# A change to a kernel

A Trainium2 kernel in raw Bass. Each change is traced through the code before it is run; then its result is given, and at the end why.

## The inputs

From the reference program:

~~~python
kernel_name = 'mk_adaln_d2_jaxref_r8_3477c4'
~~~

The reference program's inputs, by name, type and shape:

~~~text
L0_attn_x: float32 [8, 512, 128]
L0_attn_Wq: float32 [128, 128]
L0_attn_bq: float32 [128]
L0_attn_Wk: float32 [128, 128]
L0_attn_bk: float32 [128]
L0_attn_Wv: float32 [128, 128]
L0_attn_bv: float32 [128]
L0_attn_Wo: float32 [128, 128]
L0_attn_bo: float32 [128]
L0_attn_conv_w: float32 [8, 1, 3]
L0_attn_conv_b: float32 [8]
L0_ffn_g1: float32 [128]
L0_ffn_be1: float32 [128]
L0_ffn_mix_w: float32 [128, 128]
L0_ffn_mix_b: float32 [128]
L0_ffn_g2: float32 [128]
L0_ffn_be2: float32 [128]
L0_ffn_router_w: float32 [128, 8]
L0_ffn_w1: float32 [8, 128, 512]
L0_ffn_b1: float32 [8, 512]
L0_ffn_w2: float32 [8, 512, 128]
L0_ffn_b2: float32 [8, 128]
L0_c: float32 [8, 128]
L0_wmod: float32 [128, 768]
L1_attn_in_proj_w: float32 [512, 128]
L1_attn_conv_w: float32 [256, 1, 4]
L1_attn_conv_b: float32 [256]
L1_attn_x_proj_w: float32 [288, 256]
L1_attn_dt_proj_w: float32 [256, 256]
L1_attn_dt_proj_b: float32 [256]
L1_attn_A_log: float32 [256, 16]
L1_attn_D: float32 [256]
L1_attn_out_proj_w: float32 [128, 256]
L1_ffn_router_w: float32 [128, 8]
L1_ffn_router_b: float32 [8]
L1_ffn_w_c_fc: float32 [8, 128, 512]
L1_ffn_b_c_fc: float32 [8, 1, 512]
L1_ffn_w_gate: float32 [8, 128, 512]
L1_ffn_b_gate: float32 [8, 1, 512]
L1_ffn_w_c_proj: float32 [8, 512, 128]
L1_ffn_b_c_proj: float32 [8, 1, 128]
L1_c: float32 [8, 128]
L1_wmod: float32 [128, 768]
~~~

## The kernel

This version passes the check below. Parts that the changes do not touch are left out, as marked.

~~~python
from contextlib import ExitStack
import numpy as np
import concourse.bass as bass
from concourse import mybir
from concourse.alu_op_type import AluOpType as ALU
F32, BF16, F16, I32, U32 = mybir.dt.float32, mybir.dt.bfloat16, mybir.dt.float16, mybir.dt.int32, mybir.dt.uint32
ACT = mybir.ActivationFunctionType
AX = mybir.AxisListType
B, S, D = 8, 512, 128
P = 128
NT = S // P
HEADS, HD = 8, 16
TOPK = int(S * 0.2)
# ... lines 14 to 23 left out
LN_EPS = 1e-5
BIG = 1e30
Q_PART = (0, 0, 0, 1, 1, 1, 2, 2)
K_PART = (0, 1, 2, 0, 1, 2, 0, 1)
# ... lines 28 to 37 stand in the diff
MIDDLE = (WIN_LO + WIN_HI) / 2.0
FULL = (TOPK + 7) // 8
class Signal:
    def __init__(self, sem, per, unit, lag, fresh):
        self.sem, self.per, self.unit, self.lag = sem, per, unit, lag
        self.when, self.fresh = [], fresh
    def up(self, ins):
        ins.then_inc(self.sem, self.unit)
        self.fresh.append(self)
        return ins
    def at(self, b, i=0):
        assert b * self.per + i >= 0
        return self.sem, (b * self.per + i + 1) * self.unit
# ... lines 51 to 53 left out
    def all(self, b):
        return self.at(b, self.per - 1)
# ... lines 56 to 58 left out
    def up(self, ins):
        ins.then_inc(self.sem, 1)
        self.n += 1
        return self.n
    def settle(self):
        self.eng.wait_ge(self.sem, self.n)
# ... lines 65 to 67 left out
def emit(nc, ctx, A, out):
    sb = lambda name, shape, dt=F32: ctx.enter_context(nc.sbuf_tensor(name, shape, dt))
    ps = lambda name, shape, dt=F32: ctx.enter_context(nc.psum_tensor(name, shape, dt))
# ... lines 71 to 73 left out
    def sig(name, per=1, unit=1, lag=None):
        one = Signal(sem(name), per, unit, lag or (0.1 if unit == 1 else 2.8), fresh)
        signals[one.sem.name] = one
        return one
    od, oa = Own(dve, sem("dve")), Own(act, sem("act"))
    s_rare = sem("rare")
# ... lines 80 to 82 left out
    fold = sb("fold", [P, 32])
    zero_bf = sb("zero_bf", [P, S], BF16)
    iota_rev = sb("iota_rev", [P, NT, E])
    halfs = sb("halfs", [P, TILES])
    minus_big = sb("minus_big", [P, P], BF16)
    ones_col = sb("ones_col", [P, 1])
# ... lines 89 to 101 left out
    wts = {n: sb("w_" + n, shape) for n, shape in EARLY + LATER}
# ... lines 103 to 131 left out
    class Space:
        def __init__(self, name, norms):
            self.nrm = sb(name + "_nrm", [P, NT, D])
            self.stats = sb(name + "_stats", [P, NT, 6]); self.mv = sb(name + "_mv", [P, NT, 2])
            self.rstd = sb(name + "_rstd", [P, NT]); self.vpe = sb(name + "_vpe", [P, NT])
            self.hT = sb(name + "_hT", [P, S])
# ... lines 138 to 140 left out
            self.var, self.rooted = sig(name + "_var", norms), sig(name + "_rooted", norms)
            self.normal, self.turned = sig(name + "_normal", norms * NT), sig(name + "_turned", norms)
            self.normed = sig(name + "_normed", norms)
    att, rest = Space("att", 1), Space("rest", 5)
# ... lines 145 to 151 stand in the diff
    parts, parts2 = both_parts[:, 0], both_parts[:, 1]
    ctx_ = both_parts[:].rearrange("p a b t -> p (a b t)").bitcast(F32)[:, 0:2 * S].rearrange("p (a t) -> p a t", a=2)
    qk = sb("qk", [P, 2, HEADS, S], BF16)
    qs, ks = qk[:, 0], qk[:, 1]
    Vp = sb("Vp", [P, NT, HEADS, 32])
    Qpad = sb("Qpad", [P, NT, HEADS, 4, HD], BF16)
    gsum = sb("gsum", [P, S])
    wmask = sb("wmask", [P, TILES, S], BF16)
    zs = [z16[:].rearrange("p i t -> p (i t)").bitcast(F32)[:, n * S:(n + 1) * S] for n in range(6)]
# ... lines 161 to 170 stand in the diff
    mx, nmx, rsum, rrec = (sb(n, [P, NT, HEADS]) for n in ("mx", "nmx", "rsum", "rrec"))
    rexp = sb("rexp", [P, HEADS, 32]); och = sb("och", [P, 2, P])
    k_ps, q_ps, v_ps, kt, qt = sig("k_ps"), sig("q_ps"), sig("v_ps"), sig("kt"), sig("qt")
# ... lines 174 to 183 stand in the diff
    scored, emph, expd = sig("scored", TILES), sig("emph", TILES), sig("expd", TILES)
    pturned, carried, mixed = sig("pturned", TILES), sig("carried", TILES), sig("mixed", TILES)
    shared, shareT, chosen, divided = sig("shared", NT), sig("shareT", NT), sig("chosen", NT), sig("divided", NT)
    proj_ps, projected, outT, attended = sig("proj_ps"), sig("projected"), sig("outT"), sig("attended")
# ... lines 188 to 197 left out
    at_f = sb("at_f", [P, PICKS, E]); beyond = sb("beyond", [P, PICKS], I32)
# ... lines 199 to 211 left out
    rowsB = rest.hT[0:NS]
# ... lines 213 to 230 left out
    def sp_setup():
# ... lines 232 to 234 left out
        xin[0].up(sp.dma_start(xr[0][:], A["x"][0].rearrange("(j p) d -> p j d", p=P)))
# ... lines 236 to 244 left out
    def pool_setup():
        built.up(pool.memset(ident[:], 0.0)); pool.wait_ge(*built.at(0, 0))
        built.up(pool.affine_select(out=ident[:], in_=ident[:], compare_op=ALU.not_equal, fill=1.0, base=0,
                                    pattern=[[-1, P]], channel_multiplier=1))
# ... lines 249 to 251 left out
        built.up(pool.affine_select(out=ob, in_=ob, compare_op=ALU.is_ge, fill=0.0, base=0,
                                    pattern=[[-HD, HEADS], [0, HD]], channel_multiplier=1)); pool.wait_ge(*built.at(0, 4))
        built.up(pool.affine_select(out=ob, in_=ob, compare_op=ALU.is_ge, fill=0.0, base=HD - 1,
                                    pattern=[[HD, HEADS], [0, HD]], channel_multiplier=-1))
        built.up(pool.memset(zero_bf[:], 0.0))
        built.up(pool.memset(ones_col[:], 1.0))
        built.up(pool.memset(minus_big[:], 0.0)); pool.wait_ge(*built.at(0, 8))
        built.up(pool.affine_select(out=minus_big[:], in_=minus_big[:], compare_op=ALU.not_equal, fill=-BIG, base=0,
                                    pattern=[[-1, P]], channel_multiplier=1))
        built.up(pool.memset(fold[:], 0.0)); pool.wait_ge(*built.at(0, 10))
        ff = fold[:].rearrange("p (h d) -> p h d", d=HD)
# ... lines 263 to 269 left out
        built.up(pool.affine_select(out=upto[:], in_=upto[:], compare_op=ALU.is_ge, fill=0.0, base=0,
# ... lines 271 to 284 left out
    def pe_setup():
        pe.wait_ge(*loaded.all(0))
        pe.wait_ge(*siluc.at(0, 0))
        for l in range(2):
            for j in range(6):
                mm = pe.matmul(att.bank[l][:, j * B:(j + 1) * B], wmod[:, l, j * P:(j + 1) * P], wts["cT"][:, l, :], start=True, stop=True)
            modp.up(mm)
        bop.up(pe.matmul(att.bank[3][:, 0:1], wts["Wo"][:], wts["bv"][:], start=True, stop=True))
    def dve_setup():
        for n in range(8 * FULL):
            cleared.up(dve.memset(places[:, n:n + 1], float(n + 1)))
        for e in range(E):
            cleared.up(dve.memset(iota_rev[:, :, e:e + 1], float(E - e)))
            cleared.up(dve.memset(base[:, :, e:e + 1], float(CAP * e - 1)))
        for tz in (Vp, Qpad, pool_pad, xpad[0], xpad[1], rexp, cmid):
# ... lines 300 to 303 left out
        for l in range(2):
            dve.wait_ge(*modp.at(0, l))
            od.up(dve.tensor_copy(modT[l][:], att.bank[l][:, 0:6 * B].rearrange("p (j b) -> p b j", b=B))); od.settle()
# ... lines 307 to 309 left out
            od.up(dve.tensor_scalar(sgn[:], modT[l][:], 0.0, 2.0, ALU.is_ge, ALU.mult)); od.settle()
            od.up(dve.tensor_scalar(sgn[:], sgn[:], 1.0, None, ALU.subtract)); od.settle()
# ... lines 312 to 317 left out
        od.up(dve.tensor_tensor(bo2[:], att.bank[3][:, 0:1], wts["bo"][:], ALU.add)); od.settle()
# ... lines 319 to 321 left out
    def dve_late():
        gbs.up(dve.tensor_scalar(gbh[:], modT[1][:, :, 5], 0.5, None, ALU.mult))
        dve.wait_ge(*turnedP.at(0))
        gbs.up(dve.tensor_tensor(gbb[:], modT[1][:, :, 5:6].broadcast_to([P, B, E]),
                                 rest.bank[0][:, 0:E].rearrange("p (a e) -> p a e", a=1).broadcast_to([P, B, E]), ALU.mult))
# ... lines 327 to 331 left out
    def pe_norm(w, b, k):
        for j in range(NT):
            yield w.normal.at(b, k * NT + j)
            pe.wait_ge(*w.normal.at(b, k * NT + j))
            mm = pe.transpose(in_tiles(w.bank[0])[:, j, :], w.nrm[:, j, :], ident[:])
        w.turned.up(mm)
        yield 1.32
    def act_norm(w, b, k, scale, shift, dst):
        yield w.turned.at(b, k)
        act.wait_ge(*w.turned.at(b, k))
        w.normed.up(act.activation(dst[:], w.bank[0][:], ACT.Identity, bias=shift, scale=scale))
        yield 0.81
    def dve_norm(w, b, k, src):
        for j in range(NT):
            od.up(dve.bn_stats(w.stats[:, j, :], src[:, j, :]))
            yield 0.26
        od.settle()
        for j in range(NT):
            od.up(dve.bn_aggr(w.mv[:, j, :], w.stats[:, j, :]))
            yield 0.13
        od.settle()
        w.var.up(dve.tensor_scalar(w.vpe[:], w.mv[:, :, 1], LN_EPS, None, ALU.add))
        yield 0.21
        yield w.rooted.at(b, k)
        dve.wait_ge(*w.rooted.at(b, k))
        for j in range(NT):
            w.normal.up(dve.tensor_scalar(w.nrm[:, j, :], src[:, j, :], w.mv[:, j, 0:1], w.rstd[:, j:j + 1],
                                          ALU.subtract, ALU.mult))
            yield 0.36
    def pool_norm(w, b, k):
        yield w.var.at(b, k)
        pool.wait_ge(*w.var.at(b, k))
        w.rooted.up(pool.tensor_tensor(w.rstd[:], w.vpe[:], halfs[:, 0:NT], ALU.pow))
        yield 1.06
    def dve_split(src, dst, res, last):
        od.up(dve.tensor_copy(dst[:, 0, :], src)); od.settle()
        od.up(dve.tensor_tensor(res, src, dst[:, 0, :], ALU.subtract)); od.settle()
        od.up(dve.tensor_copy(dst[:, 1, :], res)); od.settle()
        last.up(dve.tensor_tensor(dst[:, 2, :], res, dst[:, 1, :], ALU.subtract))
# ... lines 371 to 382 left out
    def sp_stack(b):
# ... lines 384 to 402 left out
        yield below.all(b)
        sp.wait_ge(*below.all(b))
        yield from sp_stack_k()
    def pe_prepare(b):
        bk = att.bank
        yield from pe_norm(att, b, 0)
        yield att.normed.at(b)
# ... lines 410 to 415 stand in the diff
            mm = pe.matmul(bk[2][:, j * P:(j + 1) * P], att.hT[:, j * P:(j + 1) * P], wts["Wv"][:], start=True, stop=True)
        v_ps.up(mm)
        yield 1.32
        yield centred.at(b)
        pe.wait_ge(*centred.at(b))
        for j in range(NT):
            mm = pe.transpose(in_tiles(bk[0])[:, j, :], in_tiles(att.c[1])[:, j, :], ident[:])
# ... lines 423 to 426 left out
        for j in range(NT):
            mm = pe.matmul(bk[3][:, 0:P], att.nrm[:, j, :], att.nrm[:, j, :], start=j == 0, stop=j == NT - 1)
# ... lines 429 to 443 left out
        for j in range(NT):
            mm = pe.matmul(bk[3][:, 0:TILES].rearrange("p (h j) -> p h j", j=NT)[:, :, j], att.c[0][:, j * P:(j + 1) * P], heads,
# ... lines 446 to 450 left out
    def act_prepare(b):
        bk, mod = att.bank, modT[0][:, b]
        yield from act_norm(att, b, 0, mod[:, 1:2], mod[:, 0:1], att.hT)
        yield k_ps.at(b)
        act.wait_ge(*k_ps.at(b))
        kt.up(act.activation(KT[:], bk[0][:], ACT.Identity, bias=wts["bk"][:]))
# ... lines 457 to 459 left out
        qt.up(act.activation(QT[:], bk[1][:], ACT.Identity, bias=wts["bq"][:], scale=SCALE))
        yield 0.73
        yield kturned.at(b)
        act.wait_ge(*kturned.at(b))
# ... lines 464 to 479 stand in the diff
        yield 0.72
        od.up(dve.tensor_scalar(km[:], km[:], -1.0 / S, None, ALU.mult)); od.settle()
        yield 0.19
        centred.up(dve.tensor_scalar(c1[:], KT[:], km[:], None, ALU.add))
# ... lines 484 to 511 left out
        lens.up(dve.tensor_scalar(row_ms[:], bk[3][:, 0:TILES], (S * W_LO) ** 2 / S, 2.0 ** -40, ALU.mult, ALU.max))
# ... lines 513 to 516 left out
        qres = c0[:].rearrange("p (j h d) -> p j h d", j=NT, d=HD)
        for j in range(NT):
            od.up(dve.tensor_copy(Qpad[:, j, :, 0], qrow[:, j]))
            yield 0.26
        od.settle()
        for j in range(NT):
            qread.up(dve.tensor_tensor(qres[:, j], qrow[:, j], Qpad[:, j, :, 0], ALU.subtract))
            yield 0.26
        yield qread.all(b)
        dve.wait_ge(*qread.all(b))
        od.settle()
        for j in range(NT):
            od.up(dve.tensor_copy(Qpad[:, j, :, 1], qres[:, j]))
# ... lines 530 to 596 stand in the diff
            od.up(dve.tensor_scalar(over, c, WIN_HI + 0.5, None, ALU.is_gt))
            yield 0.26
            od.up(dve.tensor_scalar(under, c, WIN_LO - 0.5, None, ALU.is_lt))
            yield 0.22
            od.settle()
            if last:
# ... lines 603 to 611 stand in the diff
                yield 0.22
                od.up(dve.tensor_tensor(v["tn"], v["tn"], t, ALU.add)); od.settle()
# ... lines 614 to 626 stand in the diff
            od.up(dve.copy_predicated(t, over, v["tn"])); od.settle()
# ... lines 628 to 668 stand in the diff
        if g:
            yield folded.at(b, g - 1)
            act.wait_ge(*folded.at(b, g - 1))
        summed.up(act.activation(gsum[:], sums[:], ACT.Copy))
        yield 0.64
    def dve_rare(ins, n):
# ... lines 675 to 731 stand in the diff
                            n = dve_rare(dve.match_replace(general[:], best[u][:, 8 * r:8 * r + 8], general[:], -BIG), n)
# ... lines 733 to 743 stand in the diff
            if lo <= i - 1 < hi:
                yield masked.at(b, i - 1)
                pool.wait_ge(*masked.at(b, i - 1))
                weighed.up(pool.tensor_scalar(wmask[:, i - 1, :], wmask[:, i - 1, :], W_HI - W_LO, W_LO, ALU.mult, ALU.add))
                yield 0.67
    def dve_guess(b):
        for w, n, v in ((lo_tc, 0, -30.0), (lo_tc, 1, float(S)), (hi_tc, 0, 30.0), (hi_tc, 1, 0.0)):
            od.up(dve.memset(w[:, n, :], v))
        aim.up(dve.memset(tc[:, 0, :], GUESS))
        yield 0.3
    def pe_rescale(b):
        yield pooled.at(b)
        pe.wait_ge(*pooled.at(b))
        pool_ps.up(pe.matmul(att.bank[0][:], ones_block[:], att.c[0][:], start=True, stop=True))
        yield 1.09
    def act_rescale(b):
        yield pool_ps.at(b)
        act.wait_ge(*pool_ps.at(b))
        padded.up(act.activation(pool_pad[:, 1:S + 1], att.bank[0][:], ACT.Copy))
        yield 0.64
    def dve_rescale(b):
        c0, c1, c2 = att.c
        cw = wts["attn_cw"]
        for g in range(GROUPS):
            yield keyed.at(b, g)
            dve.wait_ge(*keyed.at(b, g))
# ... lines 770 to 782 left out
        od.up(dve.tensor_tensor(c1[:], KT[:], c2[:], ALU.mult)); od.settle()
# ... lines 784 to 786 left out
    lbank, tbank, obank = att.bank[0:2], att.bank[2], att.bank[3]
# ... lines 788 to 797 left out
    def pe_softmax(b):
        yield stacked.at(b, 13)
        pe.wait_ge(*stacked.at(b, 13))
        for i in range(TILES + 4):
            if i < TILES:
# ... lines 803 to 808 left out
            if 0 <= i - 3 < TILES:
# ... lines 810 to 821 left out
            if 0 <= i - 1 < TILES:
# ... lines 823 to 834 left out
    def act_softmax(b):
        for i in range(TILES + 4):
            if 0 <= i - 1 < TILES:
# ... lines 838 to 841 left out
                oa.up(act.activation(nmx[:, j, h:h + 1], mx[:, j, h:h + 1], ACT.Copy, scale=-1.0)); oa.settle()
# ... lines 843 to 846 left out
                expd.up(act.activation(prob[u], tsc[u], ACT.Exp, bias=nmx[:, j, h:h + 1], accum_out=rsum[:, j, h:h + 1]))
                yield 0.88
            if 0 <= i - 2 < TILES:
# ... lines 850 to 855 left out
                carried.up(act.activation(pT[n % 2], in_tiles(tbank), ACT.Copy))
                yield 0.53
    def dve_softmax(b):
        for i in range(TILES + 4):
            if i < TILES:
# ... lines 861 to 866 left out
                emph.up(dve.tensor_tensor_reduce(tsc[u], lbank[u][:], wmask[:, h * NT + j, :], 1.0 / W_LO, -BIG, ALU.mult,
                                                 ALU.max, mx[:, j, h:h + 1]))
                yield 0.74
            if i >= 3 and (i - 3) % HEADS == HEADS - 1:
# ... lines 871 to 876 left out
                od.up(dve.reciprocal(rrec[:, j], rsum[:, j])); od.settle()
                yield 0.23
                shared.up(dve.tensor_copy(rexp[:, :, 0:HD], rrec[:, j].rearrange("p (h a) -> p h a", a=1).broadcast_to([P, HEADS, HD])))
# ... lines 880 to 891 left out
    def pe_project(b):
        bk = att.bank
# ... lines 894 to 901 left out
        for j in range(NT):
            mm = pe.transpose(in_tiles(bk[1])[:, j, :], in_tiles(att.c[0])[:, j, :], ident[:])
        outT.up(mm)
        yield 1.32
    def act_project(b):
        yield proj_ps.at(b)
        act.wait_ge(*proj_ps.at(b))
        projected.up(act.activation(att.c[0][:], att.bank[0][:], ACT.Identity, bias=gbo[:, b:b + 1], scale=modT[0][:, b, 2:3]))
        yield 0.82
    def dve_project(b):
        yield outT.at(b)
        dve.wait_ge(*outT.at(b))
        attended.up(dve.tensor_tensor(xr[b % 3][:], xr[b % 3][:], in_tiles(att.bank[1]), ALU.add))
# ... lines 915 to 924 left out
    def dve_add(b, n):
        yield turned_back.at(b, 2 + n)
        dve.wait_ge(*turned_back.at(b, 2 + n))
        added.up(dve.tensor_tensor(xr[b % 3][:], xr[b % 3][:], in_tiles(rest.bank[1]), ALU.add))
        yield 0.72
    def dve_split_stacked(src, last):
        od.up(dve.tensor_copy(cpart[:], src)); od.settle()
        od.up(dve.tensor_tensor(cres[:], src, cpart[:], ALU.subtract)); od.settle()
        od.up(dve.tensor_copy(cmid[:], cres[:])); od.settle()
        od.up(dve.tensor_copy(cpart[32:64], cmid[32:64]))
        last.up(dve.tensor_tensor(cpart[64:96], cres[64:96], cmid[64:96], ALU.subtract))
# ... lines 936 to 939 left out
    def bcast(v):
        return v[:].rearrange("p (j a) -> p j a", a=1).broadcast_to([P, NT, E])
    def dve_first_max(src, oh, vmax, scratch):
        od.up(dve.tensor_reduce(vmax[:], src[:], AX.X, ALU.max)); od.settle()
        od.up(dve.tensor_tensor(scratch[:], src[:], bcast(vmax), ALU.is_equal)); od.settle()
        od.up(dve.tensor_tensor(scratch[:], scratch[:], iota_rev[:], ALU.mult)); od.settle()
        od.up(dve.tensor_reduce(sv["m"][:], scratch[:], AX.X, ALU.max)); od.settle()
        od.up(dve.tensor_tensor(oh[:], scratch[:], bcast(sv["m"]), ALU.is_equal)); od.settle()
    def pe_router(name):
        for j in range(NT):
            mm = pe.matmul(rest.bank[2][:, j * E:(j + 1) * E], rest.hT[:, j * P:(j + 1) * P], wts[name][:], start=True, stop=True)
# ... lines 951 to 998 left out
    def dve_mixture0(b):
        bk, (c0, c1, c2) = rest.bank, rest.c
        yield attended.at(b)
        dve.wait_ge(*attended.at(b))
# ... lines 1003 to 1202 left out
        softe.up(act.activation(e, e, ACT.Exp, scale=-1.0))
# ... lines 1204 to 1406 left out
        for n, bank in enumerate((bk[0], bk[1], bk[3])):
# ... lines 1408 to 1419 left out
        for n, bank in enumerate((bk[0], bk[1], bk[3])):
# ... lines 1421 to 1425 left out
    def dve_mixture1(b):
# ... lines 1427 to 1430 left out
        yield from dve_norm(rest, b, 4, xr[b % 3])
        yield lg_ps.at(b, 1)
        dve.wait_ge(*lg_ps.at(b, 1))
        od.up(dve.tensor_tensor(sm["lg"][:], logits, wts["router1_b"][:].rearrange("p (a e) -> p a e", a=1).broadcast_to([P, NT, E]), ALU.add)); od.settle()
# ... lines 1435 to 1443 left out
        expl.up(dve.tensor_tensor(sv["s"][:], sv["v2"][:], sv["v1"][:], ALU.subtract))
# ... lines 1445 to 1447 left out
        at = bk[1][:, 0:PICKS * E].rearrange("p (m e) -> p m e", e=E)
        od.up(dve.scalar_tensor_tensor(at_f[:], at, float(CAP), oh12[:], ALU.is_gt, ALU.mult)); od.settle()
        yield 0.25
        with nc.allow_low_precision(reason="whole numbers"):
            od.up(dve.tensor_reduce(beyond[:], at_f[:], AX.X, ALU.add)); od.settle()
            yield 0.27
        od.up(dve.scalar_tensor_tensor(at_f[:], at, float(CAP), base[:], ALU.min, ALU.add)); od.settle()
# ... lines 1455 to 1457 left out
        with nc.allow_low_precision(reason="whole numbers"):
            routed.up(dve.tensor_reduce(slot[:], at_f[:], AX.X, ALU.add))
# ... lines 1460 to 1464 left out
        routed.up(dve.copy_predicated(goes[:], beyond[:], spare[:]))
# ... lines 1466 to 1470 left out
        od.up(dve.reciprocal(sv["p1"][:], sv["s"][:])); od.settle()
# ... lines 1472 to 1474 left out
    def pool_mixture1(b):
        yield from pool_norm(rest, b, 4)
# ... lines 1477 to 1481 left out
        for m in range(PICKS):
            sent_in.up(pool.indirect_dma_start(slots, bass.IndirectOffsetOnAxis(ap=goes[:, m:m + 1], axis=0),
                                               rest.nrm[:, m % NT, :], None))
# ... lines 1485 to 1532 left out
    def act_experts1(b):
# ... lines 1534 to 1536 left out
        for n in range(STEPS1):
            if n < n_all:
# ... lines 1539 to 1543 left out
                kept1.up(act.activation(hid[n % 2], bk[n % 2][:, 0:CAP], ACT.Identity, bias=wts["bfcT"][:, n:n + 1]))
                yield 0.36
            if n >= 4 and (n - 4) % FC == 0 and (n - 4) // FC < E:
# ... lines 1547 to 1552 left out
                tanhs.up(act.activation(acts[e % 2], prods[e % 2], ACT.Tanh, scale=0.5))
                yield 0.62
            if n >= 8 and (n - 8) % FC == 0 and (n - 8) // FC < E:
# ... lines 1556 to 1558 left out
                resd.up(act.activation(resT[:, e * CAP:(e + 1) * CAP], bk[2 + e % 2][:, 0:CAP], ACT.Identity,
                                       bias=gbb[:, b, e:e + 1], scale=gbh[:, b:b + 1]))
                yield 0.38
        for n in range(3):
# ... lines 1563 to 1565 left out
            if n < 2:
                res_rows.up(act.activation(rowsS[:, 4 * n:4 * n + 4, :], in_tiles(bk[n]), ACT.Copy))
                yield 0.62
            else:
                oa.up(act.activation(rowsS[:, 8, :], bk[n][:, 0:P], ACT.Copy))
                yield 0.32
                res_rows.up(act.activation(rowsS[0:SLOTS - 9 * P, 9, :], bk[n][0:SLOTS - 9 * P, P:2 * P], ACT.Copy))
# ... lines 1573 to 1592 left out
    def dve_finish(b):
        yield fetched.all(b)
        dve.wait_ge(*fetched.all(b))
        x = xr[b % 3]
# ... lines 1597 to 1609 left out
    def sp_finish(b):
# ... lines 1611 to 1616 left out
        sent.up(sp.dma_start(out[b].rearrange("(j p) d -> p j d", p=P), xr[b % 3][:]))
        yield 0.45
    def sp_rows():
        for b in range(1, B):
# ... lines 1621 to 1623 left out
            xin[b % 3].up(sp.dma_start(xr[b % 3][:], A["x"][b].rearrange("(j p) d -> p j d", p=P)))
# ... lines 1625 to 1641 left out
    every = range(B)
    def pe_attention():
        for b in every:
            yield from pe_prepare(b)
            yield from pe_rescale(b)
            yield from pe_softmax(b)
            yield from pe_project(b)
# ... lines 1649 to 1656 stand in the diff
    def dve_attention():
# ... lines 1658 to 1668 stand in the diff
    def sp_attention():
        for b in every:
            yield from sp_stack(b)
    def pe_refills():
        for b in every:
            yield stacked.at(b, 10)
# ... lines 1675 to 1698 stand in the diff
                yield from pool_choice(b, g)
    def pe_rest():
        yield late.all(0)
        pe.wait_ge(*late.all(0))
# ... lines 1703 to 1706 left out
        for b in every:
# ... lines 1708 to 1713 left out
    def act_rest():
        yield late.all(0)
        act.wait_ge(*late.all(0))
        for b in every:
# ... lines 1718 to 1723 left out
    def dve_rest():
# ... lines 1725 to 1729 left out
        for b in every:
# ... lines 1731 to 1736 left out
    def pool_rest():
        pool_one_hots()
        yield 20.0
        for b in every:
            for k in range(3):
                yield from pool_norm(rest, b, k)
# ... lines 1743 to 1746 left out
    def dve_finishes():
        for b in every:
            yield from dve_finish(b)
    def pool_finishes():
        for b in every:
            yield from pool_finish(b)
    def sp_finishes():
        for b in every:
            yield from sp_finish(b)
    def sp_rest():
        for b in every:
            yield from sp_mamba(b)
            yield from sp_mixture1(b)
    def weave(chains, beside):
# ... lines 1761 to 1771 left out
        while heads:
            best = None
            for t, ready in heads.items():
# ... lines 1775 to 1781 left out
                if best is None or start < best[0] - NEAR or (start < best[0] + NEAR and behind < best[1]):
                    best = start, behind, t
            start, _, t = best
# ... lines 1785 to 1788 left out
            elif isinstance(said, float):
# ... lines 1790 to 1798 left out
    NEAR = 0.3
    sp_setup(); pool_setup(); act_setup(); pe_setup(); dve_setup()
    for eng in (pe, act, dve, pool, sp):
        started(eng)
# ... lines 1803 to 1809 stand in the diff
def kernel(**inputs):
    import concourse.bacc as bacc
    from concourse.bass_utils import run_bass_kernel_spmd
    a = {k: np.asarray(v) for k, v in inputs.items()}
    col = lambda v: np.ascontiguousarray(v.reshape(P, 1))
    chunks = lambda v, n: np.ascontiguousarray(v.reshape(n, P, *v.shape[1:]).swapaxes(0, 1))
# ... lines 1816 to 1842 left out
    data = {k: np.ascontiguousarray(v) for k, v in data.items()}
    nc = bacc.Bacc("TRN2", target_bir_lowering=False, num_devices=1)
    aps = {k: nc.dram_tensor("in_" + k, v.shape, mybir.dt.from_np(v.dtype), kind="ExternalInput").ap() for k, v in data.items()}
# ... lines 1846 to 1848 left out
    r = run_bass_kernel_spmd(nc, [{"in_" + k: v for k, v in data.items()}], core_ids=[0])
    return r.results[0]["out"]
~~~

## The check

Each version is built for the chip and then run in the instruction-level simulator with its race detector on. The run must end, and the outputs must be finite and agree with the reference within bounds. A version can fail by a data race, a semaphore race, a deadlock, NaN or inf, wrong values, a read of memory that it has not written, or a refusal by the build. The simulator fills memory that was never written with NaN and refuses most reads of bytes that still belong to an earlier tile.

## Change 1, to the kernel above

~~~diff
--- before.py
+++ after.py
@@ -28,10 +28,9 @@
 TILES = NT * HEADS
 GROUPS = 4
 GT = TILES // GROUPS
-HALVES = 2
-HT = TILES // HALVES
+ZT = TILES // 2
 GUESS = 0.87
-SIGNS = (4, 7, 7, 7, 0)
+SIGNS = (8, 14, 14, 14, 0)
 SLOPE = 1.0 / 143.0
 ROUNDS = len(SIGNS)
 WIN_LO, WIN_HI = TOPK - 8, TOPK - 1
@@ -145,7 +144,7 @@
     in_tiles = lambda t: t[:].rearrange("p (a b) -> p a b", b=P)
     xr = [sb(f"xr{i}", [P, NT, D]) for i in range(3)]
     xin, sent = [sig(f"xin{i}", 1, 16) for i in range(3)], sig("sent", 1, 16)
-    z16 = sb("z16", [P, HT, S], F16)
+    z16 = sb("z16", [P, ZT, S], F16)
     wmod = z16[:].rearrange("p i t -> p (i t)").bitcast(F32)[:, 0:12 * P].rearrange("p (l n) -> p l n", l=2)
     QT = sb("QT", [P, S]); KT = sb("KT", [P, S])
     both_parts = sb("both_parts", [P, 2, 3, S], BF16)
@@ -161,10 +160,17 @@
     prob, tsc, pT = zs[0:2], zs[2:4], [t.rearrange("p (a b) -> p a b", b=P) for t in zs[4:6]]
     best = [sb(f"best{u}", [P, 8 * FULL]) for u in range(2)]; pick = sb("pick", [P, 8 * FULL])
     general = att.c[0]
+    lent = [both_parts[:].rearrange("p a b t -> p (a b t)"), att.nrm[:].rearrange("p j d -> p (j d)"), att.hT[:], gsum[:],
+            att.c[1][:], att.c[0][:]]
+    z_at = [z16[:, i, :] for i in range(ZT)]
+    for t in lent:
+        t = t.bitcast(F16)
+        z_at += [t[:, n:n + S] for n in range(0, t.shape[1], S)]
+    assert len(z_at) == TILES
     tc, lo_tc, hi_tc, d_tc = (sb(n, [P, 2, TILES]) for n in ("tc", "lo_tc", "hi_tc", "d_tc"))
     g_ = {n: sb("g_" + n, [P, TILES]) for n in ("tn", "r", "rank", "v", "bad")}
     gi = {n: sb("gi_" + n, [P, 1, TILES], I32) for n in ("over", "under")}
-    flagf = sb("flagf", [1, HALVES, HT + 1]); flag = sb("flag", [1, HALVES, HT + 1], I32)
+    flagf = sb("flagf", [1, TILES + 1]); flag = sb("flag", [1, TILES + 1], I32)
     row_ms, row_scale = sb("row_ms", [P, TILES]), sb("row_scale", [P, TILES])
     km = sb("km", [P, 1]); gram = sb("gram", [P, P])
     pool_pad = sb("pool_pad", [P, S + 2])
@@ -174,10 +180,10 @@
     centred, kturned, krows, gram_ps, gramd = sig("centred"), sig("kturned"), sig("krows"), sig("gram_ps"), sig("gramd")
     qturned, gq_ps, qgq, len_ps, lens, roots = sig("qturned"), sig("gq_ps"), sig("qgq"), sig("len_ps"), sig("lens"), sig("roots")
     splitted, bounced, stacked = sig("splitted", 3), sig("bounced", 9, 16, 3.5), sig("stacked", 14, 16, 6.0)
-    qread = sig("qread", NT)
+    qread, qcut = sig("qread", NT), sig("qcut", NT)
     raw, zed = sig("raw", TILES), sig("zed", TILES)
-    aim, signed, counted = sig("aim", 1 + HALVES * (ROUNDS - 1)), sig("signed", HALVES * sum(SIGNS)), sig("counted", HALVES)
-    tallied, ranked = sig("tallied", HALVES), sig("ranked", HALVES)
+    aim, signed, counted = sig("aim", ROUNDS), sig("signed", sum(SIGNS)), sig("counted")
+    tallied, ranked = sig("tallied"), sig("ranked")
     below, masked, weighed, gathered = sig("below", TILES), sig("masked", TILES), sig("weighed", TILES), sig("gathered", TILES)
     summed, folded, keyed = sig("summed", GROUPS), sig("folded", GROUPS), sig("keyed", GROUPS)
     pooled, pool_ps, padded = sig("pooled"), sig("pool_ps"), sig("padded")
@@ -410,6 +416,9 @@
         pe.wait_ge(*att.normed.at(b))
         k_ps.up(pe.matmul(bk[0][:], wts["Wk"][:], att.hT[:], start=True, stop=True))
         yield 1.09
+        if b:
+            yield attended.at(b - 1)
+            pe.wait_ge(*attended.at(b - 1))
         q_ps.up(pe.matmul(bk[1][:], wts["Wq"][:], att.hT[:], start=True, stop=True))
         yield 1.09
         for j in range(NT):
@@ -464,16 +473,19 @@
         krows.up(act.activation(att.nrm[:], in_tiles(bk[0]), ACT.Copy))
         yield 0.63
     def pool_prepare(b):
-        yield from pool_norm(att, b, 0)
         yield lens.at(b)
         pool.wait_ge(*lens.at(b))
         roots.up(pool.tensor_tensor(row_scale[:], row_ms[:], halfs[:], ALU.pow))
         yield 1.20
+    def dve_rows(b):
+        yield xin[b % 3].at(b // 3)
+        dve.wait_ge(*xin[b % 3].at(b // 3))
+        if b:
+            yield counted.at(b - 1)
+            dve.wait_ge(*counted.at(b - 1))
+        yield from dve_norm(att, b, 0, xr[b % 3])
     def dve_prepare(b):
         bk, (c0, c1, c2) = att.bank, att.c
-        yield xin[b % 3].at(b // 3)
-        dve.wait_ge(*xin[b % 3].at(b // 3))
-        yield from dve_norm(att, b, 0, xr[b % 3])
         yield kt.at(b)
         dve.wait_ge(*kt.at(b))
         od.up(dve.tensor_reduce(km[:], KT[:], AX.X, ALU.add)); od.settle()
@@ -530,67 +542,63 @@
             yield 0.20
         od.settle()
         for j in range(NT):
-            od.up(dve.tensor_tensor(Qpad[:, j, :, 2], qres[:, j], Qpad[:, j, :, 1], ALU.subtract))
+            qcut.up(dve.tensor_tensor(Qpad[:, j, :, 2], qres[:, j], Qpad[:, j, :, 1], ALU.subtract))
             yield 0.27
     def pe_raw(i, bank, stop):
         j, h = i % NT, i // NT
         return pe.matmul(bank[:], qs[:, h, j * P:(j + 1) * P], ks[:, h, :], start=True, stop=stop)
-    def pe_refill(b, g):
-        for i in range(g * HT, (g + 1) * HT):
-            if i:
-                yield zed.at(b, i - 1)
-                pe.wait_ge(*zed.at(b, i - 1))
-            raw.up(pe_raw(i, att.bank[0], True))
+    def pe_refill(b):
+        for i in range(TILES):
+            if i >= 3:
+                yield zed.at(b, i - 3)
+                pe.wait_ge(*zed.at(b, i - 3))
+            raw.up(pe_raw(i, att.bank[i % 3], True))
             yield 0.40
-    def act_refill(b, g):
+    def act_refill(b):
         yield roots.at(b)
         act.wait_ge(*roots.at(b))
-        if g:
-            yield ranked.at(b, g - 1)
-            act.wait_ge(*ranked.at(b, g - 1))
-        for i in range(g * HT, (g + 1) * HT):
+        for i in range(TILES):
+            if i == TILES - 2:
+                yield qcut.all(b)
+                act.wait_ge(*qcut.all(b))
             yield raw.at(b, i)
             act.wait_ge(*raw.at(b, i))
-            zed.up(act.activation(z16[:, i % HT, :], att.bank[0][:], ACT.Copy, scale=row_scale[:, i:i + 1]))
+            zed.up(act.activation(z_at[i], att.bank[i % 3][:], ACT.Copy, scale=row_scale[:, i:i + 1]))
             yield 0.63
-    def aimed(b, g, k):
-        return aim.at(b, 0 if k == 0 else 1 + g * (ROUNDS - 1) + k - 1)
-    def act_search(b, g):
+    def act_search(b):
         for k in range(ROUNDS):
             for n in range(SIGNS[k]):
-                i = (g + 1) * HT - 1 - n
+                i = TILES - 1 - n
                 if n == 0:
-                    yield aimed(b, g, k)
-                    act.wait_ge(*aimed(b, g, k))
+                    yield aim.at(b, k)
+                    act.wait_ge(*aim.at(b, k))
                 if k == 0:
                     yield zed.at(b, i)
                     act.wait_ge(*zed.at(b, i))
-                signed.up(act.activation(wmask[:, i, :], z16[:, i % HT, :], ACT.Sign, scale=-1.0, bias=tc[:, 0, i:i + 1],
+                signed.up(act.activation(wmask[:, i, :], z_at[i], ACT.Sign, scale=-1.0, bias=tc[:, 0, i:i + 1],
                                          accum_out=tc[:, 1, i:i + 1]))
                 yield 0.73
-    def dve_search(b, g):
-        sl = slice(g * HT, (g + 1) * HT)
-        v = {n: w[:, sl] for n, w in g_.items()}
-        t, c, tl, cl = tc[:, 0, sl], tc[:, 1, sl], lo_tc[:, 0, sl], lo_tc[:, 1, sl]
-        over, under = gi["over"][:, 0, sl], gi["under"][:, 0, sl]
-        over2, under2 = (gi[n][:, :, sl].broadcast_to([P, 2, HT]) for n in ("over", "under"))
+    def dve_search(b):
+        v = {n: w[:] for n, w in g_.items()}
+        t, c, tl, cl = tc[:, 0], tc[:, 1], lo_tc[:, 0], lo_tc[:, 1]
+        over, under = gi["over"][:, 0], gi["under"][:, 0]
+        over2, under2 = (gi[n][:].broadcast_to([P, 2, TILES]) for n in ("over", "under"))
         for k in range(ROUNDS):
             last = k == ROUNDS - 1
             od.settle()
-            yield aimed(b, g, k)
-            dve.wait_ge(*aimed(b, g, k))
-            for n in range(HT - SIGNS[k]):
-                i = g * HT + n
+            yield aim.at(b, k)
+            dve.wait_ge(*aim.at(b, k))
+            for i in range(TILES - SIGNS[k]):
                 if k == 0:
                     yield zed.at(b, i)
                     dve.wait_ge(*zed.at(b, i))
-                od.up(dve.tensor_scalar(wmask[:, i, :], z16[:, i % HT, :], tc[:, 0, i:i + 1], None, ALU.is_ge, ALU.add,
+                od.up(dve.tensor_scalar(wmask[:, i, :], z_at[i], tc[:, 0, i:i + 1], None, ALU.is_ge, ALU.add,
                                         accum_out=tc[:, 1, i:i + 1]))
                 yield 0.67
             if SIGNS[k]:
-                by_act = tc[:, 1, (g + 1) * HT - SIGNS[k]:(g + 1) * HT]
-                yield signed.at(b, g * sum(SIGNS) + sum(SIGNS[:k + 1]) - 1)
-                dve.wait_ge(*signed.at(b, g * sum(SIGNS) + sum(SIGNS[:k + 1]) - 1))
+                by_act = tc[:, 1, TILES - SIGNS[k]:]
+                yield signed.at(b, sum(SIGNS[:k + 1]) - 1)
+                dve.wait_ge(*signed.at(b, sum(SIGNS[:k + 1]) - 1))
                 od.up(dve.tensor_scalar(by_act, by_act, -0.5, S / 2.0, ALU.mult, ALU.add))
                 yield 0.26
             od.settle()
@@ -603,9 +611,9 @@
                 counted.up(dve.tensor_tensor(v["bad"], over, under, ALU.max))
                 yield 0.21
                 continue
-            od.up(dve.copy_predicated(lo_tc[:, :, sl], over2, tc[:, :, sl]))
+            od.up(dve.copy_predicated(lo_tc[:], over2, tc[:]))
             yield 0.25
-            od.up(dve.copy_predicated(hi_tc[:, :, sl], under2, tc[:, :, sl]))
+            od.up(dve.copy_predicated(hi_tc[:], under2, tc[:]))
             yield 0.25
             if k < 2:
                 od.up(dve.tensor_scalar(v["tn"], c, -MIDDLE, SLOPE, ALU.add, ALU.mult)); od.settle()
@@ -614,13 +622,13 @@
                 yield 0.22
             else:
                 od.settle()
-                od.up(dve.tensor_tensor(d_tc[:, :, sl], lo_tc[:, :, sl], hi_tc[:, :, sl], ALU.subtract)); od.settle()
+                od.up(dve.tensor_tensor(d_tc[:], lo_tc[:], hi_tc[:], ALU.subtract)); od.settle()
                 yield 0.24
-                od.up(dve.reciprocal(v["r"], d_tc[:, 1, sl])); od.settle()
+                od.up(dve.reciprocal(v["r"], d_tc[:, 1])); od.settle()
                 yield 0.24
                 od.up(dve.scalar_tensor_tensor(v["r"], cl, -MIDDLE, v["r"], ALU.add, ALU.mult)); od.settle()
                 yield 0.22
-                od.up(dve.tensor_tensor(v["r"], v["r"], d_tc[:, 0, sl], ALU.mult)); od.settle()
+                od.up(dve.tensor_tensor(v["r"], v["r"], d_tc[:, 0], ALU.mult)); od.settle()
                 yield 0.22
                 od.up(dve.tensor_tensor(v["tn"], tl, v["r"], ALU.subtract)); od.settle()
                 yield 0.22
@@ -628,41 +636,42 @@
             yield 0.24
             aim.up(dve.copy_predicated(t, under, v["tn"]))
             yield 0.24
-    xbank, sums = att.bank[1:3], att.bank[3]
-    def pe_choice(b, g):
-        lo, hi = g * GT, (g + 1) * GT
-        half = lo // HT
-        if g:
-            yield keyed.at(b, g - 1)
-            pe.wait_ge(*keyed.at(b, g - 1))
-        if lo % HT == 0:
-            yield counted.at(b, half)
-            pe.wait_ge(*counted.at(b, half))
-            tallied.up(pe.matmul(sums[0:1, 0:HT], ones_col[:], g_["bad"][:, lo:lo + HT], start=True, stop=True))
-            yield 0.12
-        yield ranked.at(b, half)
-        pe.wait_ge(*ranked.at(b, half))
-        for i in range(lo, hi + 2):
-            if i < hi:
-                if i >= 2:
-                    yield masked.at(b, i - 2)
-                    pe.wait_ge(*masked.at(b, i - 2))
-                pe_raw(i, xbank[i % 2], False)
+    xbank, sums = att.bank[0:3], att.bank[3]
+    def pe_choice(b):
+        yield counted.at(b)
+        pe.wait_ge(*counted.at(b))
+        tallied.up(pe.matmul(sums[0:1, 0:TILES], ones_col[:], g_["bad"][:], start=True, stop=True))
+        yield 0.12
+        yield ranked.at(b)
+        pe.wait_ge(*ranked.at(b))
+        m = 0
+        for i in range(TILES + 3):
+            if i < TILES:
+                if i >= 3:
+                    yield masked.at(b, i - 3)
+                    pe.wait_ge(*masked.at(b, i - 3))
+                pe_raw(i, xbank[i % 3], False)
                 yield 0.40
-                below.up(pe.matmul(xbank[i % 2][:], minus_big[:], wmask[:, i, :], start=False, stop=True))
+                below.up(pe.matmul(xbank[i % 3][:], minus_big[:], wmask[:, i, :], start=False, stop=True))
                 yield 0.33
-            if i - 2 >= lo:
-                j, h = (i - 2) % NT, (i - 2) // NT
+            if i > GT and i % GT == 2:
+                g = i // GT - 1
+                yield summed.at(b, g)
+                pe.wait_ge(*summed.at(b, g))
+                folded.up(pe.matmul(sums[32 * g:32 * (g + 1), :], fold[:], gsum[:], start=True, stop=True))
+                yield 1.09
+            while m < min(i - 1, TILES) and (m == 0 or m % GT or i >= m + 3):
+                j, h = m % NT, m // NT
                 o = 64 * (h % 2)
-                yield weighed.at(b, i - 2)
-                pe.wait_ge(*weighed.at(b, i - 2))
-                gathered.up(pe.matmul(sums[o:o + 64, :], Qpad[:, j, h].rearrange("p a d -> p (a d)"), wmask[:, i - 2, :],
+                if m and m % GT == 0:
+                    yield keyed.at(b, m // GT - 1)
+                    pe.wait_ge(*keyed.at(b, m // GT - 1))
+                yield weighed.at(b, m)
+                pe.wait_ge(*weighed.at(b, m))
+                gathered.up(pe.matmul(sums[o:o + 64, :], Qpad[:, j, h].rearrange("p a d -> p (a d)"), wmask[:, m, :],
                                       start=j == 0, stop=j == NT - 1))
                 yield 0.45
-        yield summed.at(b, g)
-        pe.wait_ge(*summed.at(b, g))
-        folded.up(pe.matmul(sums[32 * g:32 * (g + 1), :], fold[:], gsum[:], start=True, stop=True))
-        yield 1.09
+                m += 1
     def act_choice(b, g):
         yield gathered.at(b, (g + 1) * GT - 1)
         act.wait_ge(*gathered.at(b, (g + 1) * GT - 1))
@@ -675,57 +684,53 @@
         ins.then_inc(s_rare, 1)
         dve.wait_ge(s_rare, n)
         return n + 1
-    def dve_ranks(b, half):
-        lo, hi = half * HT, (half + 1) * HT
-        sl, fl, few = slice(lo, hi), flagf[:, half], flag[:, half]
-        yield tallied.at(b, half)
-        dve.wait_ge(*tallied.at(b, half))
-        od.up(dve.tensor_copy(fl[:, 0:HT], sums[0:1, 0:HT])); od.settle()
+    def dve_ranks(b):
+        over = gi["over"][:, 0]
+        yield tallied.at(b)
+        dve.wait_ge(*tallied.at(b))
+        od.up(dve.tensor_copy(flagf[:, 0:TILES], sums[0:1, 0:TILES])); od.settle()
         yield 0.19
-        od.up(dve.tensor_reduce(fl[:, HT:HT + 1], fl[:, 0:HT], AX.X, ALU.add)); od.settle()
+        od.up(dve.tensor_reduce(flagf[:, TILES:TILES + 1], flagf[:, 0:TILES], AX.X, ALU.add)); od.settle()
         yield 0.19
-        od.up(dve.tensor_copy(few, fl)); od.settle()
+        od.up(dve.tensor_copy(flag[:], flagf[:])); od.settle()
         yield 0.70
-        rare = dve.value_load(few[0:1, HT:HT + 1], min_val=0, max_val=P * HT)
+        rare = dve.value_load(flag[0:1, TILES:TILES + 1], min_val=0, max_val=P * TILES)
         with dve.If(rare > 0):
-            n = dve_rare(dve.copy_predicated(tc[:, 0, sl], gi["over"][:, 0, sl], hi_tc[:, 0, sl]), 1)
-            n = dve_rare(dve.copy_predicated(tc[:, 1, sl], gi["over"][:, 0, sl], hi_tc[:, 1, sl]), n)
-            for i in range(lo, hi):
-                n = dve_rare(dve.tensor_scalar(wmask[:, i, :], z16[:, i % HT, :], tc[:, 0, i:i + 1], None, ALU.is_ge), n)
+            n = dve_rare(dve.copy_predicated(tc[:, 0], over, hi_tc[:, 0]), 1)
+            n = dve_rare(dve.copy_predicated(tc[:, 1], over, hi_tc[:, 1]), n)
+            for i in range(TILES):
+                n = dve_rare(dve.tensor_scalar(wmask[:, i, :], z_at[i], tc[:, 0, i:i + 1], None, ALU.is_ge), n)
             dve.sem_clear(s_rare)
-        ranked.up(dve.tensor_scalar(g_["rank"][:, sl], tc[:, 1, sl], -1.0, float(TOPK), ALU.mult, ALU.add))
+        ranked.up(dve.tensor_scalar(g_["rank"][:], tc[:, 1], -1.0, float(TOPK), ALU.mult, ALU.add))
         yield 0.30
-    def dve_choice(b, g):
-        lo, hi = g * GT, (g + 1) * GT
-        half = lo // HT
-        if lo % HT == 0:
-            yield from dve_ranks(b, half)
+    def dve_choice(b):
+        yield from dve_ranks(b)
         picked = {}
-        for i in range(lo, hi + 2):
-            if lo <= i - 1 < hi:
+        for i in range(TILES + 3):
+            if 0 <= i - 1 < TILES:
                 dve.wait_ge(od.sem, picked[i - 1])
-                masked.up(dve.scalar_tensor_tensor(wmask[:, i - 1, :], xbank[(i - 1) % 2][:], g_["v"][:, i - 1:i], wmask[:, i - 1, :],
+                masked.up(dve.scalar_tensor_tensor(wmask[:, i - 1, :], xbank[(i - 1) % 3][:], g_["v"][:, i - 1:i], wmask[:, i - 1, :],
                                                    ALU.is_ge, ALU.add))
                 yield 0.78
-            if i < hi:
+            if i < TILES:
                 u = i % 2
                 yield below.at(b, i)
                 dve.wait_ge(*below.at(b, i))
                 if i - 2 in picked:
                     dve.wait_ge(od.sem, picked[i - 2])
-                od.up(dve.max(best[u][:, 0:8], xbank[u][:]))
+                od.up(dve.max(best[u][:, 0:8], xbank[i % 3][:]))
                 yield 0.62
-                bad = dve.value_load(flag[0:1, half, i % HT:i % HT + 1], min_val=0, max_val=P)
-                if i == lo:
-                    yield ranked.at(b, half)
-                    dve.wait_ge(*ranked.at(b, half))
+                bad = dve.value_load(flag[0:1, i:i + 1], min_val=0, max_val=P)
+                if i == 0:
+                    yield ranked.at(b)
+                    dve.wait_ge(*ranked.at(b))
                 od.settle()
                 picked[i] = od.up(dve.scalar_tensor_tensor(pick[:, 8 * u:8 * u + 8], places[:, 0:8], g_["rank"][:, i:i + 1], best[u][:, 0:8],
                                                            ALU.is_equal, ALU.mult, accum_out=g_["v"][:, i:i + 1]))
                 yield 0.32
                 with dve.If(bad > 0):
                     od.settle()
-                    n = dve_rare(dve.tensor_copy(general[:], xbank[u][:]), 1)
+                    n = dve_rare(dve.tensor_copy(general[:], xbank[i % 3][:]), 1)
                     for r in range(FULL):
                         n = dve_rare(dve.max(best[u][:, 8 * r:8 * r + 8], general[:]), n)
                         if r < FULL - 1:
@@ -733,11 +738,13 @@
                     n = dve_rare(dve.scalar_tensor_tensor(pick[:], places[:], g_["rank"][:, i:i + 1], best[u][:], ALU.is_equal, ALU.mult,
                                                           accum_out=g_["v"][:, i:i + 1]), n)
                     dve.sem_clear(s_rare)
-        ch = slice(32 * g, 32 * (g + 1))
-        yield folded.at(b, g)
-        dve.wait_ge(*folded.at(b, g))
-        keyed.up(dve.tensor_tensor(att.c[2][ch, :], KT[ch, :], sums[ch, :], ALU.mult))
-        yield 0.72
+            if i > GT and i % GT == 2:
+                g = i // GT - 1
+                ch = slice(32 * g, 32 * (g + 1))
+                yield folded.at(b, g)
+                dve.wait_ge(*folded.at(b, g))
+                keyed.up(dve.tensor_tensor(att.c[2][ch, :], KT[ch, :], sums[ch, :], ALU.mult))
+                yield 0.72
     def pool_choice(b, g):
         lo, hi = g * GT, (g + 1) * GT
         for i in range(lo, hi + 2):
@@ -1649,8 +1656,7 @@
     def act_attention():
         for b in every:
             yield from act_prepare(b)
-            for g in range(HALVES):
-                yield from act_search(b, g)
+            yield from act_search(b)
             yield from act_rescale(b)
             yield from act_softmax(b)
             yield from act_project(b)
@@ -1658,11 +1664,16 @@
         for b in every:
             yield from dve_prepare(b)
             yield from dve_guess(b)
-            for g in range(HALVES):
-                yield from dve_search(b, g)
+            yield from dve_search(b)
             yield from dve_rescale(b)
             yield from dve_softmax(b)
             yield from dve_project(b)
+    def dve_norms():
+        for b in every:
+            yield from dve_rows(b)
+    def pool_norms():
+        for b in every:
+            yield from pool_norm(att, b, 0)
     def pool_attention():
         for b in every:
             yield from pool_prepare(b)
@@ -1675,24 +1686,20 @@
             pe.wait_ge(*stacked.at(b, 10))
             yield qread.all(b)
             pe.wait_ge(*qread.all(b))
-            for g in range(HALVES):
-                yield from pe_refill(b, g)
+            yield from pe_refill(b)
     def act_refills():
         for b in every:
-            for g in range(HALVES):
-                yield from act_refill(b, g)
+            yield from act_refill(b)
     def pe_choices():
         for b in every:
-            for g in range(GROUPS):
-                yield from pe_choice(b, g)
+            yield from pe_choice(b)
     def act_choices():
         for b in every:
             for g in range(GROUPS):
                 yield from act_choice(b, g)
     def dve_choices():
         for b in every:
-            for g in range(GROUPS):
-                yield from dve_choice(b, g)
+            yield from dve_choice(b)
     def pool_choices():
         for b in every:
             for g in range(GROUPS):
@@ -1803,7 +1810,7 @@
     weave(((537.0, 0.0, (("pe", pe_rest()), ("act", act_rest()), ("dve", dve_rest()), ("pool", pool_rest()), ("sp", sp_rest()),
                     ("dve", dve_finishes()), ("pool", pool_finishes()), ("sp", sp_finishes()))),
            (481.0, 1.3, (("pe", pe_choices()), ("act", act_choices()), ("dve", dve_choices()), ("pool", pool_choices()),
-                         ("pe", pe_attention()), ("act", act_attention()), ("dve", dve_attention()), ("pool", pool_attention()),
+                         ("pe", pe_attention()), ("act", act_attention()), ("dve", dve_attention()), ("pool", pool_attention()), ("dve", dve_norms()), ("pool", pool_norms()),
                          ("sp", sp_attention()), ("pe", pe_refills()), ("act", act_refills())))),
           (("sp", sp_rows()), ("sp", sp_ups()), ("sp", sp_downs())))
     sp.wait_ge(*sent.at(B - 1))
~~~

### Trace

1. Hunks in order.
- Constants: HALVES/HT go, ZT=16, SIGNS becomes (8,14,14,14,0), sum 50.
- z16 keeps 16 tiles by name ZT.
- `lent`/`z_at`: 16 more F16 tiles aliased on both_parts, att.nrm, att.hT, gsum, c1, c0; flagf/flag become [1,33].
- Signals: qcut added; aim 5, signed 50, counted/tallied/ranked 1 per row.
- pe_prepare: wait on attended(b-1) before q_ps into bank 1.
- Norm moves to dve_rows/dve_norms and pool_norms, gated on counted(b-1).
- Last Qpad subtraction signals qcut.
- Refill: 32 tiles, banks 0 to 2.
- Search: all 32 columns at once.
- pe_choice/dve_choice: one 32-tile pipeline over banks 0 to 2, with sums in bank 3.
- dve_ranks: whole width. Chains and weave list follow.

2. Shapes. both_parts holds 2·3·512 = 3072 bf16, giving 6 tiles of 512. Each F32 buffer of 512 becomes 1024 F16, giving 2 tiles; five of them give 10. 16+6+10 = 32, so the assert holds. Map: 16–21 both_parts, 22–23 nrm, 24–25 hT, 26–27 gsum, 28–29 c1, 30–31 c0. flagf goes from 34 to 33 elements, so space does not grow. Activation output and VectorE reads of F16 in SBUF are the same kinds as before.

3. Is a lent buffer still being read when `zed` writes it? `act_refill` waits `roots.at(b)`, which follows lens, hence len_ps, the gram matmuls on nrm, the v_ps reads of hT and the c1 transposes. The c0 buffer is used later as qres; its last reads are the four qcut subtractions, and `if i == TILES - 2:` waits `qcut.all(b)` before tile 30. gsum was last read by `folded(b-1,3)`, which keyed and the whole softmax follow. These five buffers close.

4. both_parts is read by the bounce DMAs. Raw matmuls wait `stacked.at(b, 10)`, so ACT writes tile 16 after 11 of 14 stackings. Whether all nine bounces are finished by then stands in left-out lines of `sp_stack`. The three remaining stackings, by their place after `below.all`, read what was bounced earlier. The printed lines show no read of both_parts left open; this stays a residual risk.

5. Refill banks. Raw 0, 1, 2 go to banks 0, 1, 2; raw 3 waits zed 0, raw 31 waits zed 28. Before the first three, PE waits `qread.all(b)`. DVE signals qread after `od.settle()`, so its od-signalled reads of banks made before that point are finished. Bank 1's q_ps was read by qt, and bank 2's v_ps consumer is left out but precedes roots or qread if it lies in the DVE gap. No overlap is visible.

6. Search counts. aim per row: one in dve_guess plus rounds 0 to 3 gives 5, and `aim.at(b,k)` for k=0..4 matches. Round 0: DVE takes tiles 0–23, ACT 31 down to 24, with signed index 7 waited; round 1 waits 21, round 2 35, round 3 49. Round 4 has SIGNS 0 and DVE does all 32. Each tile gets its zed wait in round 0 on the engine that reads it; the later DVE reads of tiles 18–23 and above follow signed increments that followed zed 31. counted therefore implies all zed and all signed.

7. pe_choice against dve_choice. i=0..2 fill banks 0..2 after `ranked`, which follows all zed reads. i=3 waits masked 0; DVE posts that at its i=1. At i=9, m runs to 7 and gathers the last tile of group 0. At i=10 PE issues below 10 (needs masked 7), then folded 0 after summed 0; m=8 is held because i < 11. DVE at i=10 does masked 9, max 10, then waits folded 0 and posts keyed 0. At i=11 PE gathers 8 and 9 after keyed 0; weighed 9 needs masked 9, already posted at DVE i=10. At the end, i=33 gathers 31, i=34 folds g=3, and DVE i=34 posts keyed 3. Folds fall at 10, 18, 26, 34: four of them. No circle is found.

8. Bank 3 in that pipeline: tallied writes partition 0, DVE copies it and settles before ranked, and gathered comes after ranked. summed reads before folded writes; keyed reads before the next gathered. Bank i%3 is overwritten only after masked(i-3), which waits `picked`, itself issued after `od.settle()` for the max. The bank-collision hazard that the Trainium skill's page "PSUM — Partial Sum Buffer" describes is guarded here by whole-bank waits.

9. What did the old norm order supply? normal(b) used to come after dve_project(b-1) on DVE, so PE could write bank 1 safely. Now it may come early. pe_norm's bank 0 write follows pe_project(b-1), whose outT transposes need projected, the bank 0 reader. q_ps to bank 1 has the new attended wait, covering `in_tiles(att.bank[1])`; v_ps and bank 3 come after it on PE. KT is rewritten by ACT only after k_ps(b), behind PE's whole softmax. Closed.

10. Early nrm write. dve_rows(b) waits counted(b-1), but the rare branch in dve_ranks(b-1) reads `z_at[i]` for 22 and 23, which lie in nrm, after counted. Could normal(b) be placed before that branch on DVE? No explicit wait on ranked separates them. Norm first needs 4·0.26 + 4·0.13 + 0.21 = 1.77, then a Pool pow of 1.06 and two signal lags, about 3 µs. Ranks needs tallied (0.12) and about 1.1 of DVE work. Start ties between equal chains keep the earlier listed, and dve_choices precedes dve_norms. The weave therefore very likely emits the branch first; DVE then runs it in order, and `dve_rare` waits every instruction. The branch also runs only when a row misses the window. Likely harmless, not enforced.

11. Other norm hazards: vpe is rewritten after rooted(b-1); rstd after var(b), which follows the old normals on DVE, with settles for od operations. hT is rewritten by ACT after turned(b), behind pe_project(b-1). z16's aliases prob/tsc/pT are written in softmax, after choice. `general` on c0 is written only after ranks has read tiles 30 and 31. gsum is written by summed after gathered, so after ranked.

12. Weighing: no certain fault appears. The riskiest accesses are the nrm overwrite of step 10, kept behind by the weave's timing, and both_parts tiles 16–21, gated by `pe.wait_ge(*stacked.at(b, 10))`. The c0 reuse is closed by the qcut wait. Forecast: the version passes, with a race or wrong values as the remainder.

Verdict before the run: it passes the check (chance of passing: 73 in 100).

### Result

The version passed the check.

## Why change 1 passed

A near version failed with a data race:

~~~text
PsumBankConflict: PSUM bank conflict (core 0): PE WRITE(ps_att1) and the earlier DVE READ(ps_att1) both use PSUM bank 1, partitions 0-31, and nothing orders them: the earlier instruction is DVE instruction #565 and engine PE is only synchronized with DVE instructions through #564.
Prior Instruction I-4629 : DVE TensorTensor wait:S[s_outT]>=1 out=[dt.float32@xr0_set:[[512, 128], [1, 512]]] in=[dt.float32@xr0_set:[[512, 128], [1, 512]], dt.float32@ps_att1_set:[[512, 128], [1, 512]]] op=AluOpType.add  update:S[s_attended]++1
[cut]
~~~

From that version to this one:

~~~diff
--- before.py
+++ after.py
@@ -417,4 +417,7 @@
         k_ps.up(pe.matmul(bk[0][:], wts["Wk"][:], att.hT[:], start=True, stop=True))
         yield 1.09
+        if b:
+            yield attended.at(b - 1)
+            pe.wait_ge(*attended.at(b - 1))
         q_ps.up(pe.matmul(bk[1][:], wts["Wq"][:], att.hT[:], start=True, stop=True))
         yield 1.09
~~~

The weakest place is PSUM bank 1 between two rows. In the kernel before the change, `dve_prepare(b)` ran `dve_norm` itself. It came after `dve_project(b - 1)` in the one DVE chain, so `normal(b)`, then `turned`, `normed` and the `q_ps` matmul, all followed the add that reads `in_tiles(att.bank[1])`.

The change moves the norm into `dve_norms`, gated by the row's `xin` signal and, after the first row, by `counted.at(b - 1)`. The `counted` signal comes before the softmax and projection of row b-1, so `normal(b)` no longer carries that order.

The new `pe.wait_ge(*attended.at(b - 1))` before `q_ps` restores it. The near version lacks exactly these lines. Its message names the reader, I-4629, which updates `s_attended`, as DVE instruction #565, while PE is synchronized only through #564. The PE writer is not named; it is likely `q_ps`, PE's first printed bank 1 write after the `outT` transposes.

The rule comes from the message: two engines on the same bank and partitions need an ordering. The Trainium skill's page "PSUM — Partial Sum Buffer" says the same by bank and quadrant, and that the hardware does not arbitrate. Bank 0 needs no new wait: `outT` transposes read `att.c[0]`, which `projected` wrote while reading bank 0.

The trace in hindsight. Step 9 decided the case: it saw that the norm may now come early and closed bank 1 with the `attended` wait. The near run confirms that this wait is needed.

Recounted: 16+6+10 = 32 tiles, SIGNS sum 50, signed waits at 7, 21, 35, 49, folds at 10, 18, 26, 34.

Step 4 rested on left-out lines of `sp_stack`; the passing run reports no conflict there. Steps 3 and 5 also lean on left-out consumers. Step 10 guessed the order from the weave, whose code is partly left out. No printed wait on `ranked` keeps `normal(b)` behind the rare branch's reads of tiles 22 and 23. Whether the run took that branch is not shown, so this stays open.

To carry over. When work is moved out of an engine's chain so that it can start earlier, list the PSUM banks that its consumers overwrite, and check that each old reader on another engine is still waited for, as `attended` is here.
